# A change to a kernel

A Trainium2 kernel in Tile for eight cores. Each change is traced through the code before it is run; then its result is given, and at the end why.

## The inputs

From the reference program:

~~~python
kernel_name = 'mk_perceiver_d1_seqx_r2_e166c1'
~~~

The reference program's inputs, by name, type and shape, before any split over the cores:

~~~text
x: bfloat16 [4, 128, 512]
ctx_1024: bfloat16 [4, 2048, 512]
L0_xattn_Wq: bfloat16 [512, 512]
L0_xattn_bq: bfloat16 [512]
L0_xattn_Wk: bfloat16 [512, 512]
L0_xattn_bk: bfloat16 [512]
L0_xattn_Wv: bfloat16 [512, 512]
L0_xattn_bv: bfloat16 [512]
L0_xattn_Wo: bfloat16 [512, 512]
L0_xattn_bo: bfloat16 [512]
L0_attn_w_qkv: bfloat16 [1536, 512]
L0_attn_b_qkv: bfloat16 [1536]
L0_ffn_Wr: bfloat16 [512, 8]
L0_ffn_br: bfloat16 [8]
L0_ffn_W1: bfloat16 [8, 512, 1024]
L0_ffn_b1: bfloat16 [8, 1024]
L0_ffn_W2: bfloat16 [8, 1024, 512]
L0_ffn_b2: bfloat16 [8, 512]
~~~

## The kernel

This version passes the check below.

~~~python
import contextlib
import concourse.bass as bass
from concourse import mybir
from concourse.masks import make_identity
from concourse.replica_groups import get_hbm_peer
BF = mybir.dt.bfloat16
FH = mybir.dt.float16
F32 = mybir.dt.float32
I32 = mybir.dt.int32
ALU = mybir.AluOpType
ACTF = mybir.ActivationFunctionType
AX = mybir.AxisListType
ET = mybir.EngineType
EPS = 1e-5
ISQ = 1.0 / (32.0 ** 0.5)
ALL8 = ("core_a", "core_b", "hbm")
G8 = [list(range(8))]
ZHI, ZLO = 1e30, 1e-30
def input_shard_spec():
    return {
        "x": (("core_a", "core_b"), None, None),
        "ctx_1024": (("core_a", "core_b"), "hbm", None),
        "L0_ffn_W1": (ALL8, None, None),
        "L0_ffn_W2": (ALL8, None, None),
        "L0_ffn_b1": (ALL8, None),
        "L0_ffn_b2": (ALL8, None),
    }
def kernel(tc, ins, outs):
    nc = tc.nc
    out = outs[0]
    x, ctx = ins["x"], ins["ctx_1024"]
    with contextlib.ExitStack() as es:
        sb = es.enter_context(tc.sbuf_pool(name="sb", bufs=1))
        wk = es.enter_context(tc.sbuf_pool(name="wk", bufs=3))
        ps = es.enter_context(tc.psum_pool(name="ps", bufs=1))
        def T(shape, dt, name):
            return sb.tile(shape, dt, name=name)
        def W(shape, dt):
            return ps.tile(shape, dt, name="w", tag="w", bufs=3)
        def B(tag, shape, dt):
            return ps.tile(shape, dt, name=tag, tag=tag)
        pid_s = nc.sync.partition_id()
        pid_v = nc.vector.partition_id()
        pid_a = nc.scalar.partition_id()
        x_sb = T([128, 512], BF, "x_sb")
        cx = T([128, 8, 512], BF, "cx")
        wq = T([128, 4, 512], BF, "wq")
        wkk = T([128, 4, 512], BF, "wkk")
        wv = T([128, 4, 512], BF, "wv")
        wo = T([128, 4, 512], BF, "wo")
        wqn = T([128, 12, 512], BF, "wqn")
        xo = T([128, 512], BF, "xo")
        w1 = T([128, 4, 1024], BF, "w1")
        w2 = T([128, 8, 512], BF, "w2")
        wr = T([128, 4, 8], BF, "wr")
        rows = T([1, 5640], BF, "rows")
        def kpn(w):
            return w.rearrange("(k p) n -> p k n", p=128)
        def ctl(eng, a, b):
            eng.dma_start(out=cx[:, a:b, :], in_=ctx[0, 128 * a:128 * b, :].rearrange("(t p) d -> p t d", p=128))
        nc.sync.dma_start(out=x_sb[:], in_=x[0])
        ctl(nc.scalar, 0, 2)
        nc.sync.dma_start(out=wkk[:], in_=kpn(ins["L0_xattn_Wk"]))
        ctl(nc.scalar, 2, 4)
        nc.sync.dma_start(out=wq[:], in_=kpn(ins["L0_xattn_Wq"]))
        nrow = {}
        off = 0
        for nm, src, n in (("bk", ins["L0_xattn_bk"], 512), ("bq", ins["L0_xattn_bq"], 512), ("bv", ins["L0_xattn_bv"], 512)):
            nc.gpsimd.dma_start(out=rows[:, off:off + n], in_=src[:].unsqueeze(0))
            nrow[nm] = (off, n)
            off += n
        nc.sync.dma_start(out=wv[:], in_=kpn(ins["L0_xattn_Wv"]))
        ctl(nc.scalar, 4, 8)
        nc.sync.dma_start(out=wqn[:], in_=ins["L0_attn_w_qkv"].rearrange("(o p) d -> p o d", p=128))
        nc.sync.dma_start(out=wo[:], in_=kpn(ins["L0_xattn_Wo"]))
        jj = pid_s % 2
        nc.sync.dma_start(out=xo[0:64, :], in_=x[0, bass.ds(jj * 64, 64), :])
        nc.sync.dma_start(out=xo[64:128, :], in_=x[0].rearrange("(h j q) d -> j h q d", h=16, j=2)[bass.ds(jj, 1)])
        for nm, src, n in (("bo", ins["L0_xattn_bo"][:].unsqueeze(0), 512), ("bqkv", ins["L0_attn_b_qkv"][:].unsqueeze(0), 1536),
                           ("b1", ins["L0_ffn_b1"][:], 1024), ("b2", ins["L0_ffn_b2"][:], 512), ("br", ins["L0_ffn_br"][:].unsqueeze(0), 8)):
            nc.gpsimd.dma_start(out=rows[:, off:off + n], in_=src)
            nrow[nm] = (off, n)
            off += n
        nc.sync.dma_start(out=w1[:], in_=kpn(ins["L0_ffn_W1"][0]))
        nc.sync.dma_start(out=w2[:], in_=kpn(ins["L0_ffn_W2"][0]))
        nc.sync.dma_start(out=wr[:], in_=kpn(ins["L0_ffn_Wr"]))
        def row(nm, a=0, n=None):
            o, m = nrow[nm]
            return rows[:, o + a:o + a + (m if n is None else n)]
        idf = T([128, 128], F32, "idf")
        make_identity(nc, idf[:])
        idb = T([128, 128], BF, "idb")
        nc.vector.tensor_copy(idb[:], idf[:])
        idh = T([128, 128], FH, "idh")
        nc.vector.tensor_copy(idh[:], idf[:])
        ones = T([1, 128], BF, "ones")
        nc.vector.memset(ones[:], 1.0)
        onec = T([128, 1], BF, "onec")
        nc.vector.memset(onec[:], 1.0)
        mhalf = T([128, 1], F32, "mhalf")
        nc.gpsimd.memset(mhalf[:], -0.5)
        def stats(src, n, o=0):
            st = wk.tile([128, 6], F32, name="st")[o:o + n]
            mv = wk.tile([128, 2], F32, name="mv")[o:o + n]
            rs = wk.tile([128, 1], F32, name="rs")[o:o + n]
            ve = wk.tile([128, 1], F32, name="ve")[o:o + n]
            nc.vector.bn_stats(st, src)
            nc.vector.bn_aggr(mv, st)
            nc.vector.tensor_scalar(ve, mv[:, 1:2], EPS, None, op0=ALU.add)
            nc.gpsimd.tensor_tensor(rs, ve, mhalf[o:o + n, :], op=ALU.pow)
            return mv[:, 0:1], rs
        def ln(src, n, dst, o=0):
            m, rs = stats(src, n, o)
            nc.vector.tensor_scalar(dst, src, m, rs, op0=ALU.subtract, op1=ALU.mult)
            return m, rs
        xn = T([128, 512], FH, "xn")
        ln(x_sb[:], 128, xn[:])
        xnT = T([128, 4, 128], FH, "xnT")
        pt = W([128, 4, 128], FH)
        for k in range(4):
            nc.tensor.transpose(pt[:, k, :], xn[:, k * 128:(k + 1) * 128], idh[:])
        nc.vector.tensor_copy(xnT[:], pt[:])
        bcol = T([128, 2, 4], F32, "bcol")
        pb = W([128, 2, 4], F32)
        for i, nm in enumerate(("bq", "bk")):
            for c in range(4):
                nc.tensor.matmul(pb[:, i, c:c + 1], row(nm, 128 * c, 128), ones[:, 0:1], start=True, stop=True)
        nc.vector.tensor_copy(bcol[:], pb[:])
        qT = T([128, 4, 128], FH, "qT")
        def qproj():
            pq = W([128, 4, 128], F32)
            for c in range(4):
                for k in range(4):
                    nc.tensor.matmul(pq[:, c, :], wq[:, k, c * 128:(c + 1) * 128], xnT[:, k, :], start=(k == 0), stop=(k == 3))
            for c in range(4):
                nc.vector.tensor_scalar(qT[:, c, :], pq[:, c, :], bcol[:, 0, c:c + 1], None, op0=ALU.add)
        cT = T([128, 4, 1024], BF, "cT")
        kT = T([128, 4, 1024], BF, "kT")
        Z = T([128, 8, 4, 4], F32, "Z")
        pv = B("pv", [128, 4, 128], F32)
        def trans(i):
            p = W([128, 4, 128], BF)
            for k in range(4):
                nc.tensor.transpose(p[:, k, :], cx[:, i, k * 128:(k + 1) * 128], idb[:])
            nc.vector.tensor_copy(cT[:, :, i * 128:(i + 1) * 128], p[:])
        def kproj(g):
            for c in range(4):
                p = W([128, 512], F32)
                for k in range(4):
                    nc.tensor.matmul(p[:], wkk[:, k, c * 128:(c + 1) * 128], cT[:, k, g * 512:(g + 1) * 512], start=(k == 0), stop=(k == 3))
                nc.scalar.activation(kT[:, c, g * 512:(g + 1) * 512], p[:], ACTF.Identity, bias=bcol[:, 1, c:c + 1])
        def stile(i, exact=False):
            E = wk.tile([128, 4, 4, 128], BF, name="E")
            scs = [B(f"sc{r}", [128, 4, 128], F32) for r in range(4)]
            for c in range(4):
                for r in range(4):
                    nc.tensor.matmul(scs[r][:, c, :], kT[32 * r:32 * r + 32, c, i * 128:(i + 1) * 128], qT[32 * r:32 * r + 32, c, :], start=True, stop=True)
            for r in range(4):
                if exact:
                    m = wk.tile([128, 4], F32, name="smax")
                    d = wk.tile([128, 4, 128], F32, name="sdif", bufs=1)
                    nc.vector.tensor_reduce(m[:], scs[r][:], axis=AX.X, op=ALU.max)
                    nc.vector.tensor_tensor(d[:], scs[r][:], m[:].unsqueeze(2).broadcast_to([128, 4, 128]), op=ALU.subtract)
                    nc.scalar.activation(E[:, r], d[:], ACTF.Exp, scale=ISQ)
                else:
                    nc.scalar.activation(E[:, r], scs[r][:], ACTF.Exp, scale=ISQ)
            p = W([128, 512], F32)
            for k in range(4):
                nc.tensor.matmul(p[:], cT[:, k, i * 128:(i + 1) * 128], wv[:, k, :], start=(k == 0), stop=False)
            nc.tensor.matmul(p[:], ones[:], row("bv"), start=False, stop=True)
            t1 = wk.tile([128, 4, 4, 64], BF, name="t1")
            nc.vector.tensor_tensor(t1[:], E[:, :, :, 0:64], E[:, :, :, 64:128], op=ALU.add)
            t2 = wk.tile([128, 4, 4, 32], BF, name="t2")
            nc.vector.tensor_tensor(t2[:], t1[:, :, :, 0:32], t1[:, :, :, 32:64], op=ALU.add)
            nc.vector.tensor_reduce(Z[:, i], t2[:], axis=AX.X, op=ALU.add)
            rz = wk.tile([128, 4, 4], F32, name="rz")
            nc.vector.reciprocal(rz[:], Z[:, i])
            vs = wk.tile([128, 4, 4, 32], BF, name="vs")
            nc.vector.tensor_tensor(vs[:], p[:].rearrange("p (c r d) -> p c r d", c=4, r=4), rz[:].rearrange("p r c -> p c r").unsqueeze(3).broadcast_to([128, 4, 4, 32]), op=ALU.mult)
            for c in range(4):
                for r in range(4):
                    nc.tensor.matmul(pv[32 * r:32 * r + 32, c, :], vs[:, c, r, :], E[:, r, c, :], start=(i == 0 and c == 0), stop=(i == 7), tile_position=(0, 32 * r), skip_group_check=True)
        for i in range(4):
            trans(i)
        kproj(0)
        qproj()
        for i in range(4):
            stile(i)
            trans(4 + i)
        kproj(1)
        for i in range(4, 8):
            stile(i)
        wrf = T([128, 4, 8], F32, "wrf")
        nc.gpsimd.tensor_copy(wrf[:], wr[:])
        iot = T([64, 8], F32, "iot")
        nc.gpsimd.iota(iot[:], pattern=[[1, 8]], base=0, channel_multiplier=0, allow_small_or_imprecise_dtypes=True)
        du = T([64, 16], F32, "du")
        dt4 = T([64, 4], F32, "dt4")
        m16 = T([128, 16], F32, "m16")
        sel = T([128, 4, 4, 16], BF, "sel")
        nc.gpsimd.memset(sel[:], 0.0)
        zz = T([128, 2], F32, "zz")
        nc.vector.tensor_reduce(zz[:, 0:1], Z[:].rearrange("p a b c -> p (a b c)"), axis=AX.X, op=ALU.max)
        nc.vector.tensor_reduce(zz[:, 1:2], Z[:].rearrange("p a b c -> p (a b c)"), axis=AX.X, op=ALU.min)
        zb = T([128, 1], F32, "zb")
        nc.vector.tensor_scalar(zb[:], zz[:, 0:1], ZHI, None, op0=ALU.is_gt)
        bad = T([128, 1], BF, "bad")
        nc.vector.scalar_tensor_tensor(bad[:], zz[:, 1:2], ZLO, zb[:], op0=ALU.is_lt, op1=ALU.add)
        pf = W([1, 1], F32)
        nc.tensor.matmul(pf[:], bad[:], onec[:], start=True, stop=True)
        fl = T([1, 1], I32, "fl")
        nc.vector.tensor_scalar(fl[:], pf[:], 0.5, None, op0=ALU.is_gt)
        flv = nc.values_load(fl[0:1, 0:1], engines=(ET.PE, ET.DVE, ET.Activation), min_val=0, max_val=1)
        with tc.If(flv != 0):
            for i in range(8):
                stile(i, exact=True)
        aS = T([128, 2, 4, 128], BF, "aS")
        aO = T([128, 2, 4, 128], BF, "aO")
        aR = T([128, 2, 4, 128], BF, "aR")
        def evac(dst, ja, jv):
            for z in range(2):
                pvr = pv[:].rearrange("p c (h j q) -> p c h j q", j=2, q=4)
                d1 = dst[:, z, :, 0:64]
                d2 = dst[:, z, :, 64:128].rearrange("p c (h q) -> p c h q", q=4)
                if z == 0:
                    nc.scalar.copy(d1, pv[:, :, bass.ds(ja * 64, 64)])
                    nc.scalar.copy(d2, pvr[:, :, :, bass.ds(ja, 1), :].rearrange("p c h j q -> p c h (j q)"))
                else:
                    nc.vector.tensor_tensor(d1, pv[:, :, bass.ds(jv * 64, 64)], dst[:, 0, :, 0:64], op=ALU.subtract)
                    nc.vector.tensor_tensor(d2, pvr[:, :, :, bass.ds(jv, 1), :].rearrange("p c h j q -> p c h (j q)"), dst[:, 0, :, 64:128].rearrange("p c (h q) -> p c h q", q=4), op=ALU.subtract)
        evac(aS, (pid_a + 1) % 2, (pid_v + 1) % 2)
        wT = T([128, 4, 1536], BF, "wT")
        with tc.collective(replica_groups=G8, shared_outs=[aR[:]], sems=1, alternate_barrier_sems=True) as cc:
            (sem,) = cc.sems
            for arm in tc.SwitchCoreId([ET.Pool], n=128):
                peer = get_hbm_peer(arm.pa)
                cc.remote_dma(aR[:], aS[:], remote_sem=sem, pid=peer.peer_pid, routing_id=peer.peer_routing_id, dma_engine_mask=peer.peer_dma_mask)
            cc.wait_inc(sem, 16, acquire=[aR[:]])
        evac(aO, pid_a % 2, pid_v % 2)
        X1 = B("sc0", [128, 512], F32)
        nc.tensor.matmul(X1[:], idb[:], xo[:], start=True, stop=False, skip_group_check=True)
        nc.tensor.matmul(X1[:], ones[:], row("bo"), start=False, stop=False, skip_group_check=True)
        for z in range(2):
            for c in range(4):
                nc.tensor.matmul(X1[:], aO[:, z, c, :], wo[:, c, :], start=False, stop=False, skip_group_check=True)
        def wtrans(o):
            p = W([128, 4, 128], BF)
            for k in range(4):
                nc.tensor.transpose(p[:, k, :], wqn[:, o, k * 128:(k + 1) * 128], idb[:])
            if o % 2 == 0:
                nc.scalar.copy(wT[:, :, o * 128:(o + 1) * 128], p[:])
            else:
                nc.vector.tensor_copy(wT[:, :, o * 128:(o + 1) * 128], p[:])
        for o in range(6):
            wtrans(o)
        with tc.high_priority():
            for z in range(2):
                for c in range(4):
                    nc.tensor.matmul(X1[:], aR[:, z, c, :], wo[:, c, :], start=False, stop=(z == 1 and c == 3), skip_group_check=True)
            h1 = T([64, 512], BF, "h1")
            ln(X1[0:64, :], 64, h1[:])
        for o in range(6, 12):
            wtrans(o)
        hT = T([128, 4, 64], BF, "hT")
        p = W([128, 4, 64], BF)
        for k in range(4):
            nc.tensor.transpose(p[:, k, :], h1[:, k * 128:(k + 1) * 128], idb[0:64, 0:64])
        nc.vector.tensor_copy(hT[:], p[:])
        qk2 = T([128, 2, 2, 2, 64], BF, "qk2")
        for hf in range(2):
            p = W([128, 2, 2, 64], F32)
            for qk in range(2):
                for c2 in range(2):
                    o = 4 * qk + 2 * hf + c2
                    nc.tensor.matmul(p[:, qk, c2, :], row("bqkv", 128 * o, 128), ones[:, 0:64], start=True, stop=False)
                    for k in range(4):
                        nc.tensor.matmul(p[:, qk, c2, :], wT[:, k, o * 128:(o + 1) * 128], hT[:, k, :], start=False, stop=(k == 3))
            if hf == 0:
                nc.vector.tensor_copy(qk2[:, hf], p[:])
            else:
                nc.scalar.copy(qk2[:, hf], p[:])
        va = T([64, 512], BF, "va")
        p = W([64, 512], F32)
        nc.tensor.matmul(p[:], ones[:, 0:64], row("bqkv", 1024, 512), start=True, stop=False)
        for k in range(4):
            nc.tensor.matmul(p[:], hT[:, k, :], wT[:, k, 1024:1536], start=False, stop=(k == 3))
        nc.scalar.copy(va[:], p[:])
        P = T([128, 4, 2, 64], BF, "P")
        m2 = T([128, 4, 2], F32, "m2")
        rs2 = T([128, 4, 2], F32, "rs2")
        Pn = T([128, 4, 2, 64], BF, "Pn")
        for r in range(4):
            sc = B("pv" if r == 0 else f"sc{r}", [128, 2, 64], F32)
            for c in range(4):
                half = c % 2
                nc.tensor.matmul(sc[64 * half:64 * half + 64, c // 2, :], qk2[32 * r:32 * r + 32, c // 2, 0, c % 2, :], qk2[32 * r:32 * r + 32, c // 2, 1, c % 2, :], start=True, stop=True, tile_position=(32 * r, 64 * half), skip_group_check=True)
            nc.vector.tensor_reduce(m2[:, r, :], sc[:], axis=AX.X, op=ALU.max)
            ssb = wk.tile([128, 2, 64], F32, name="ssb")
            nc.vector.tensor_tensor(ssb[:], sc[:], m2[:, r, :].unsqueeze(2).broadcast_to([128, 2, 64]), op=ALU.subtract)
            nc.scalar.activation(P[:, r], ssb[:], ACTF.Exp, scale=ISQ)
            nc.vector.tensor_reduce(rs2[:, r, :], P[:, r], axis=AX.X, op=ALU.add)
            nc.vector.reciprocal(rs2[:, r, :], rs2[:, r, :])
            nc.vector.tensor_tensor(Pn[:, r], P[:, r], rs2[:, r, :].unsqueeze(2).broadcast_to([128, 2, 64]), op=ALU.mult)
        PT = T([64, 8, 128], BF, "PT")
        for hf in range(2):
            p = W([64, 4, 128], BF)
            for r2 in range(2):
                for cc2 in range(2):
                    nc.tensor.transpose(p[:, r2 * 2 + cc2, :], Pn[:, 2 * hf + r2, cc2, :], idb[:])
            if hf == 0:
                nc.scalar.copy(PT[:, 0:4, :], p[:])
            else:
                nc.vector.tensor_copy(PT[:, 4:8, :], p[:])
        oT = T([32, 4, 4, 64], BF, "oT")
        for hf in range(2):
            p = W([32, 2, 4, 64], F32)
            for r2 in range(2):
                for c in range(4):
                    r = 2 * hf + r2
                    h = 4 * c + r
                    nc.tensor.matmul(p[:, r2, c, :], va[:, 32 * h:32 * h + 32], PT[:, r * 2 + c // 2, 64 * (c % 2):64 * (c % 2) + 64], start=True, stop=True, skip_group_check=True)
            if hf == 0:
                nc.scalar.copy(oT[:, 0:2], p[:])
            else:
                nc.vector.tensor_copy(oT[:, 2:4], p[:])
        oX = T([32, 16, 4, 4, 4], BF, "oX")
        nc.vector.tensor_copy(oX[:, 0:8], oT[:].rearrange("d r c (q u) -> d u c r q", u=16)[:, 0:8])
        nc.gpsimd.tensor_copy(oX[:, 8:16], oT[:].rearrange("d r c (q u) -> d u c r q", u=16)[:, 8:16])
        for u in range(16):
            nc.tensor.matmul(X1[64:128, 32 * u:32 * u + 32], oX[:, u].rearrange("d c r q -> d (c r q)"), idb[0:32, 0:32], start=False, stop=True, tile_position=(0, 64), skip_group_check=True)
        t16 = T([128, 512], BF, "t16")
        mu2, rs_2 = ln(X1[64:128, :], 64, t16[64:128, :], 64)
        tT = T([128, 256], BF, "tT")
        p = W([128, 4, 64], BF)
        for k in range(4):
            nc.tensor.transpose(p[:, k, :], t16[64:128, k * 128:(k + 1) * 128], idb[64:128, 64:128])
        nc.vector.tensor_copy(tT[:], p[:].rearrange("p k t -> p (k t)"))
        tA = T([128, 8, 256], BF, "tA")
        with tc.collective(replica_groups=G8, shared_outs=[tA[:]], sems=1) as cc:
            (sem,) = cc.sems
            inc = cc.remote_dma_broadcast_einops(tA[:], tT[:], remote_sem=sem, repeat="R p f -> S p R f")
            cc.wait_inc(sem, inc, acquire=[tA[:]])
        t32 = T([128, 512], F32, "t32")
        nc.vector.tensor_scalar(t32[64:128, :], X1[64:128, :], mu2, rs_2, op0=ALU.subtract, op1=ALU.mult)
        p = W([128, 4, 64], F32)
        for k in range(4):
            nc.tensor.transpose(p[:, k, :], t32[64:128, k * 128:(k + 1) * 128], idf[64:128, 64:128])
        tTf = T([128, 4, 64], F32, "tTf")
        nc.vector.tensor_copy(tTf[:], p[:])
        p = W([64, 8], F32)
        nc.tensor.matmul(p[:], ones[:, 0:64], row("br"), start=True, stop=False, skip_group_check=True)
        for k in range(4):
            nc.tensor.matmul(p[:], tTf[:, k, :], wrf[:, k, :], start=False, stop=(k == 3), skip_group_check=True)
        lg = T([64, 8], F32, "lg")
        nc.vector.tensor_copy(lg[:], p[:])
        mx = T([64, 8], F32, "mx")
        ix = T([64, 8], mybir.dt.uint32, "ix")
        nc.vector.max(mx[:], lg[:])
        nc.vector.max_index(ix[:], mx[:], lg[:])
        ixf = T([64, 1], F32, "ixf")
        nc.vector.tensor_copy(ixf[:], ix[:, 0:1])
        ex = T([64, 8], F32, "ex")
        nc.vector.tensor_scalar(ex[:], lg[:], mx[:, 0:1], None, op0=ALU.subtract)
        nc.scalar.activation(ex[:], ex[:], ACTF.Exp)
        se = T([64, 1], F32, "se")
        nc.vector.tensor_reduce(se[:], ex[:], axis=AX.X, op=ALU.add)
        nc.vector.reciprocal(se[:], se[:])
        Gt = T([64, 8], F32, "Gt")
        nc.vector.tensor_scalar(Gt[:], iot[:], ixf[:], se[:], op0=ALU.is_equal, op1=ALU.mult)
        GA = T([64, 8, 8], F32, "GA")
        with tc.collective(replica_groups=G8, shared_outs=[GA[:]], sems=1) as cc:
            (sem,) = cc.sems
            inc = cc.remote_dma_broadcast_einops(GA[:], Gt[:], remote_sem=sem, repeat="R p f -> S p R f")
            cc.wait_inc(sem, inc, acquire=[GA[:]])
        nc.vector.tensor_reduce(du[:], idf[0:64, 0:64].rearrange("p (t u) -> p u t", u=16), axis=AX.X, op=ALU.add)
        nc.vector.tensor_reduce(dt4[:], idf[0:64, 0:64].rearrange("p (t u) -> p t u", u=16), axis=AX.X, op=ALU.add)
        nc.vector.tensor_reduce(m16[:], idf[:].rearrange("p (r u) -> p u r", u=16), axis=AX.X, op=ALU.add)
        for t in range(4):
            nc.gpsimd.tensor_copy(sel[:, t, t, :], m16[:])
        pb1 = W([128, 8], F32)
        for m in range(8):
            nc.tensor.matmul(pb1[:, m:m + 1], row("b1", 128 * m, 128), ones[:, 0:1], start=True, stop=True)
        b1f = T([128, 8], F32, "b1f")
        nc.vector.tensor_copy(b1f[:], pb1[:])
        hm = T([128, 8, 512], BF, "hm")
        ftags = ["pv", "sc1", "sc2", "sc3"]
        for m in range(8):
            p = B(ftags[m % 4], [128, 512], F32)
            for k in range(4):
                rhs = tA[:].rearrange("p R (k t u) -> p k t R u", k=4, t=4)[:, k]
                nc.tensor.matmul(p[:], w1[:, k, m * 128:(m + 1) * 128], rhs, start=(k == 0), stop=(k == 3))
            if m % 2 == 0:
                nc.scalar.activation(hm[:, m, :], p[:], ACTF.Relu, bias=b1f[:, m:m + 1])
            else:
                nc.vector.tensor_scalar(hm[:, m, :], p[:], b1f[:, m:m + 1], 0.0, op0=ALU.add, op1=ALU.max)
        L = T([64, 8, 16], F32, "L")
        nc.vector.tensor_tensor(L[:], GA[:, :, bass.ds(pid_v, 1)].broadcast_to([64, 8, 16]), du[:].unsqueeze(1).broadcast_to([64, 8, 16]), op=ALU.mult)
        p = W([128, 4], F32)
        nc.tensor.matmul(p[:], L[:].rearrange("p a b -> p (a b)"), dt4[:], start=True, stop=True)
        g = T([128, 4], F32, "g")
        nc.vector.tensor_copy(g[:], p[:])
        ys = T([128, 4, 512], BF, "ys")
        rb = T([128, 4, 512], BF, "rb")
        of = T([128, 512], BF, "of")
        oa = T([64, 8, 512], BF, "oa")
        with tc.collective(replica_groups=G8, shared_outs=[rb[:], oa[:]], sems=4) as cc:
            pieces = [(0, 2), (2, 3), (3, 4)]
            incs = []
            for (a, b), sem in zip(pieces, cc.sems[:3]):
                for tt in range(a, b):
                    p = B(ftags[tt], [128, 512], F32)
                    nc.tensor.matmul(p[:], ones[:], row("b2"), start=True, stop=False)
                    for m in range(8):
                        nc.tensor.matmul(p[:], hm[:, m, tt * 128:(tt + 1) * 128], w2[:, m, :], start=False, stop=(m == 7))
                    nc.vector.tensor_scalar(ys[:, tt, 0:256], p[:, 0:256], g[:, tt:tt + 1], None, op0=ALU.mult)
                    nc.scalar.activation(ys[:, tt, 256:512], p[:, 256:512], ACTF.Copy, scale=g[:, tt:tt + 1])
                incs.append(cc.remote_dma_broadcast_einops(rb[:, a:b, :], ys[:, a:b, :], remote_sem=sem, rearrange="R (S u) t n -> S (R u) t n", sizes={"u": 16}))
            for (a, b), sem, inc in zip(pieces, cc.sems[:3], incs):
                cc.wait_inc(sem, inc, acquire=[rb[:, a:b, :]])
                for tt in range(a, b):
                    nc.tensor.matmul(X1[64:128, :], sel[:, tt].rearrange("p a b -> p (a b)"), rb[:, tt, :], start=False, stop=True, tile_position=(0, 64), skip_group_check=True)
            nc.vector.tensor_copy(of[64:128, 0:256], X1[64:128, 0:256])
            nc.scalar.copy(of[64:128, 256:512], X1[64:128, 256:512])
            sem = cc.sems[3]
            inc = cc.remote_dma_broadcast_einops(oa[:], of[64:128, :], remote_sem=sem, repeat="R p f -> S p R f")
            cc.wait_inc(sem, inc, acquire=[oa[:]])
        for b in range(4):
            for j in range(2):
                eng = (nc.sync, nc.scalar)[j]
                eng.dma_start(out=out[b].rearrange("(h j q) d -> j h q d", j=2, q=4)[j], in_=oa[:, 2 * b + j, :])
~~~

## The check

Each version is built for the chip and then run in the instruction-level simulator with its race detector on. The run must end, and the outputs must be finite and agree with the reference within bounds. A version can fail by a data race, a semaphore race, a deadlock, NaN or inf, wrong values, a read of memory that it has not written, or a refusal by the build. The simulator fills memory that was never written with NaN and refuses most reads of bytes that still belong to an earlier tile. Tile gives a tile its slot at its first write; tiles of one tag take their slots in the order in which the code first writes them, while other ready work may be reordered; a deadlock over slots is found when the kernel is built.

## Change 1, to the kernel above

~~~diff
--- before.py
+++ after.py
@@ -42,6 +42,33 @@
         pid_s = nc.sync.partition_id()
         pid_v = nc.vector.partition_id()
         pid_a = nc.scalar.partition_id()
+        wz = T([128, 512], BF, "wz")
+        nc.vector.memset(wz[:], 0.0)
+        onesq = T([128, 128], BF, "onesq")
+        nc.vector.memset(onesq[:], 1.0)
+        idf = T([128, 128], F32, "idf")
+        make_identity(nc, idf[:])
+        mhalf = T([128, 1], F32, "mhalf")
+        nc.gpsimd.memset(mhalf[:], -0.5)
+        brow = T([128, 4, 512], BF, "brow")
+        nc.gpsimd.memset(brow[:], 0.0)
+        idb = T([128, 128], BF, "idb")
+        nc.vector.tensor_copy(idb[:], idf[:])
+        idh = T([128, 128], FH, "idh")
+        nc.vector.tensor_copy(idh[:], idf[:])
+        iot = T([64, 8], F32, "iot")
+        nc.gpsimd.iota(iot[:], pattern=[[1, 8]], base=0, channel_multiplier=0, allow_small_or_imprecise_dtypes=True)
+        pj = T([128, 4], F32, "pj")
+        nc.vector.tensor_copy(pj[0:64, 0:1], iot[:, bass.ds(pid_v, 1)])
+        nc.vector.tensor_copy(pj[0:64, 1:2], iot[:, bass.ds(pid_v % 2, 1)])
+        nc.vector.tensor_copy(pj[0:64, 2:3], iot[:, bass.ds((pid_v + 1) % 2, 1)])
+        pja = T([64, 2], F32, "pja")
+        nc.scalar.copy(pja[:, 0:1], iot[:, bass.ds(pid_a % 2, 1)])
+        nc.scalar.copy(pja[:, 1:2], iot[:, bass.ds((pid_a + 1) % 2, 1)])
+        def warm(n, w=512):
+            pw = W([128, 512], F32)
+            for _ in range(n):
+                nc.tensor.matmul(pw[:, 0:w], wz[:, 0:128], wz[:, 0:w], start=True, stop=True)
         x_sb = T([128, 512], BF, "x_sb")
         cx = T([128, 8, 512], BF, "cx")
         wq = T([128, 4, 512], BF, "wq")
@@ -53,147 +80,152 @@
         w1 = T([128, 4, 1024], BF, "w1")
         w2 = T([128, 8, 512], BF, "w2")
         wr = T([128, 4, 8], BF, "wr")
-        rows = T([1, 5640], BF, "rows")
+        rows = T([1, 3080], BF, "rows")
         def kpn(w):
             return w.rearrange("(k p) n -> p k n", p=128)
         def ctl(eng, a, b):
             eng.dma_start(out=cx[:, a:b, :], in_=ctx[0, 128 * a:128 * b, :].rearrange("(t p) d -> p t d", p=128))
+        nrow = {}
+        def ldrow(eng, nm, src, o):
+            eng.dma_start(out=rows[:, o:o + src.shape[-1]], in_=src)
+            nrow[nm] = o
         nc.sync.dma_start(out=x_sb[:], in_=x[0])
         ctl(nc.scalar, 0, 2)
         nc.sync.dma_start(out=wkk[:], in_=kpn(ins["L0_xattn_Wk"]))
         ctl(nc.scalar, 2, 4)
+        ldrow(nc.sync, "bk", ins["L0_xattn_bk"][:].unsqueeze(0), 0)
+        ldrow(nc.sync, "bq", ins["L0_xattn_bq"][:].unsqueeze(0), 512)
         nc.sync.dma_start(out=wq[:], in_=kpn(ins["L0_xattn_Wq"]))
-        nrow = {}
-        off = 0
-        for nm, src, n in (("bk", ins["L0_xattn_bk"], 512), ("bq", ins["L0_xattn_bq"], 512), ("bv", ins["L0_xattn_bv"], 512)):
-            nc.gpsimd.dma_start(out=rows[:, off:off + n], in_=src[:].unsqueeze(0))
-            nrow[nm] = (off, n)
-            off += n
         nc.sync.dma_start(out=wv[:], in_=kpn(ins["L0_xattn_Wv"]))
-        ctl(nc.scalar, 4, 8)
+        nc.sync.dma_start(out=brow[0:1, 0, :], in_=ins["L0_xattn_bv"][:].unsqueeze(0))
+        ctl(nc.sync, 4, 6)
+        ctl(nc.sync, 6, 8)
         nc.sync.dma_start(out=wqn[:], in_=ins["L0_attn_w_qkv"].rearrange("(o p) d -> p o d", p=128))
         nc.sync.dma_start(out=wo[:], in_=kpn(ins["L0_xattn_Wo"]))
         jj = pid_s % 2
         nc.sync.dma_start(out=xo[0:64, :], in_=x[0, bass.ds(jj * 64, 64), :])
         nc.sync.dma_start(out=xo[64:128, :], in_=x[0].rearrange("(h j q) d -> j h q d", h=16, j=2)[bass.ds(jj, 1)])
-        for nm, src, n in (("bo", ins["L0_xattn_bo"][:].unsqueeze(0), 512), ("bqkv", ins["L0_attn_b_qkv"][:].unsqueeze(0), 1536),
-                           ("b1", ins["L0_ffn_b1"][:], 1024), ("b2", ins["L0_ffn_b2"][:], 512), ("br", ins["L0_ffn_br"][:].unsqueeze(0), 8)):
-            nc.gpsimd.dma_start(out=rows[:, off:off + n], in_=src)
-            nrow[nm] = (off, n)
-            off += n
+        nc.sync.dma_start(out=brow[0:1, 1, :], in_=ins["L0_xattn_bo"][:].unsqueeze(0))
+        nc.sync.dma_start(out=brow[0:1, 2, :], in_=ins["L0_attn_b_qkv"][1024:1536].unsqueeze(0))
+        nc.sync.dma_start(out=brow[0:1, 3, :], in_=ins["L0_ffn_b2"][:])
+        ldrow(nc.sync, "bqk", ins["L0_attn_b_qkv"][0:1024].unsqueeze(0), 1024)
+        ldrow(nc.sync, "b1", ins["L0_ffn_b1"][:], 2048)
+        ldrow(nc.sync, "br", ins["L0_ffn_br"][:].unsqueeze(0), 3072)
         nc.sync.dma_start(out=w1[:], in_=kpn(ins["L0_ffn_W1"][0]))
         nc.sync.dma_start(out=w2[:], in_=kpn(ins["L0_ffn_W2"][0]))
         nc.sync.dma_start(out=wr[:], in_=kpn(ins["L0_ffn_Wr"]))
-        def row(nm, a=0, n=None):
-            o, m = nrow[nm]
-            return rows[:, o + a:o + a + (m if n is None else n)]
-        idf = T([128, 128], F32, "idf")
-        make_identity(nc, idf[:])
-        idb = T([128, 128], BF, "idb")
-        nc.vector.tensor_copy(idb[:], idf[:])
-        idh = T([128, 128], FH, "idh")
-        nc.vector.tensor_copy(idh[:], idf[:])
-        ones = T([1, 128], BF, "ones")
-        nc.vector.memset(ones[:], 1.0)
-        onec = T([128, 1], BF, "onec")
-        nc.vector.memset(onec[:], 1.0)
-        mhalf = T([128, 1], F32, "mhalf")
-        nc.gpsimd.memset(mhalf[:], -0.5)
-        def stats(src, n, o=0):
+        def row(nm, a, n):
+            o = nrow[nm]
+            return rows[:, o + a:o + a + n]
+        def cols(nm, n, name):
+            t = T([128, n], F32, name)
+            pb = W([128, n], F32)
+            for c in range(n):
+                nc.tensor.matmul(pb[:, c:c + 1], row(nm, 128 * c, 128), onesq[0:1, 0:1], start=True, stop=True)
+            nc.vector.tensor_copy(t[:], pb[:])
+            return t
+        def ln(src, n, dst, o=0):
             st = wk.tile([128, 6], F32, name="st")[o:o + n]
             mv = wk.tile([128, 2], F32, name="mv")[o:o + n]
             rs = wk.tile([128, 1], F32, name="rs")[o:o + n]
-            ve = wk.tile([128, 1], F32, name="ve")[o:o + n]
             nc.vector.bn_stats(st, src)
             nc.vector.bn_aggr(mv, st)
-            nc.vector.tensor_scalar(ve, mv[:, 1:2], EPS, None, op0=ALU.add)
-            nc.gpsimd.tensor_tensor(rs, ve, mhalf[o:o + n, :], op=ALU.pow)
+            nc.gpsimd.tensor_scalar(rs, mv[:, 1:2], EPS, -0.5, op0=ALU.add, op1=ALU.pow)
+            nc.vector.tensor_scalar(dst, src, mv[:, 0:1], rs, op0=ALU.subtract, op1=ALU.mult)
             return mv[:, 0:1], rs
-        def ln(src, n, dst, o=0):
-            m, rs = stats(src, n, o)
-            nc.vector.tensor_scalar(dst, src, m, rs, op0=ALU.subtract, op1=ALU.mult)
-            return m, rs
+        warm(12)
         xn = T([128, 512], FH, "xn")
         ln(x_sb[:], 128, xn[:])
         xnT = T([128, 4, 128], FH, "xnT")
-        pt = W([128, 4, 128], FH)
-        for k in range(4):
-            nc.tensor.transpose(pt[:, k, :], xn[:, k * 128:(k + 1) * 128], idh[:])
-        nc.vector.tensor_copy(xnT[:], pt[:])
-        bcol = T([128, 2, 4], F32, "bcol")
-        pb = W([128, 2, 4], F32)
-        for i, nm in enumerate(("bq", "bk")):
-            for c in range(4):
-                nc.tensor.matmul(pb[:, i, c:c + 1], row(nm, 128 * c, 128), ones[:, 0:1], start=True, stop=True)
-        nc.vector.tensor_copy(bcol[:], pb[:])
         qT = T([128, 4, 128], FH, "qT")
-        def qproj():
-            pq = W([128, 4, 128], F32)
-            for c in range(4):
-                for k in range(4):
-                    nc.tensor.matmul(pq[:, c, :], wq[:, k, c * 128:(c + 1) * 128], xnT[:, k, :], start=(k == 0), stop=(k == 3))
-            for c in range(4):
-                nc.vector.tensor_scalar(qT[:, c, :], pq[:, c, :], bcol[:, 0, c:c + 1], None, op0=ALU.add)
         cT = T([128, 4, 1024], BF, "cT")
         kT = T([128, 4, 1024], BF, "kT")
         Z = T([128, 8, 4, 4], F32, "Z")
         pv = B("pv", [128, 4, 128], F32)
+        wT = T([128, 4, 1536], BF, "wT")
         def trans(i):
             p = W([128, 4, 128], BF)
             for k in range(4):
                 nc.tensor.transpose(p[:, k, :], cx[:, i, k * 128:(k + 1) * 128], idb[:])
             nc.vector.tensor_copy(cT[:, :, i * 128:(i + 1) * 128], p[:])
-        def kproj(g):
-            for c in range(4):
-                p = W([128, 512], F32)
-                for k in range(4):
-                    nc.tensor.matmul(p[:], wkk[:, k, c * 128:(c + 1) * 128], cT[:, k, g * 512:(g + 1) * 512], start=(k == 0), stop=(k == 3))
-                nc.scalar.activation(kT[:, c, g * 512:(g + 1) * 512], p[:], ACTF.Identity, bias=bcol[:, 1, c:c + 1])
-        def stile(i, exact=False):
-            E = wk.tile([128, 4, 4, 128], BF, name="E")
+        def wtrans(o):
+            p = W([128, 4, 128], BF)
+            for k in range(4):
+                nc.tensor.transpose(p[:, k, :], wqn[:, o, k * 128:(k + 1) * 128], idb[:])
+            if o % 3 < 2:
+                nc.scalar.copy(wT[:, :, o * 128:(o + 1) * 128], p[:])
+            else:
+                nc.vector.tensor_copy(wT[:, :, o * 128:(o + 1) * 128], p[:])
+        def kproj(g, c):
+            p = W([128, 512], F32)
+            for k in range(4):
+                nc.tensor.matmul(p[:], wkk[:, k, c * 128:(c + 1) * 128], cT[:, k, g * 512:(g + 1) * 512], start=(k == 0), stop=(k == 3))
+            nc.scalar.activation(kT[:, c, g * 512:(g + 1) * 512], p[:], ACTF.Identity, bias=bkc[:, c:c + 1])
+        def scores(i):
             scs = [B(f"sc{r}", [128, 4, 128], F32) for r in range(4)]
             for c in range(4):
                 for r in range(4):
-                    nc.tensor.matmul(scs[r][:, c, :], kT[32 * r:32 * r + 32, c, i * 128:(i + 1) * 128], qT[32 * r:32 * r + 32, c, :], start=True, stop=True)
-            for r in range(4):
-                if exact:
-                    m = wk.tile([128, 4], F32, name="smax")
-                    d = wk.tile([128, 4, 128], F32, name="sdif", bufs=1)
-                    nc.vector.tensor_reduce(m[:], scs[r][:], axis=AX.X, op=ALU.max)
-                    nc.vector.tensor_tensor(d[:], scs[r][:], m[:].unsqueeze(2).broadcast_to([128, 4, 128]), op=ALU.subtract)
-                    nc.scalar.activation(E[:, r], d[:], ACTF.Exp, scale=ISQ)
-                else:
-                    nc.scalar.activation(E[:, r], scs[r][:], ACTF.Exp, scale=ISQ)
+                    nc.tensor.matmul(scs[r][:, c, :], kT[32 * r:32 * r + 32, c, bass.ds(i * 128, 128)], qT[32 * r:32 * r + 32, c, :], start=True, stop=True)
+            return scs
+        def vproj(i):
             p = W([128, 512], F32)
             for k in range(4):
-                nc.tensor.matmul(p[:], cT[:, k, i * 128:(i + 1) * 128], wv[:, k, :], start=(k == 0), stop=False)
-            nc.tensor.matmul(p[:], ones[:], row("bv"), start=False, stop=True)
+                nc.tensor.matmul(p[:], cT[:, k, bass.ds(i * 128, 128)], wv[:, k, :], start=(k == 0), stop=False)
+            nc.tensor.matmul(p[:], onesq[:], brow[:, 0, :], start=False, stop=True)
+            return p
+        def zv(E, p, z):
             t1 = wk.tile([128, 4, 4, 64], BF, name="t1")
-            nc.vector.tensor_tensor(t1[:], E[:, :, :, 0:64], E[:, :, :, 64:128], op=ALU.add)
+            nc.vector.tensor_tensor(t1[:, 0:2], E[:, 0:2, :, 0:64], E[:, 0:2, :, 64:128], op=ALU.add)
+            nc.gpsimd.tensor_tensor(t1[:, 2:4], E[:, 2:4, :, 0:64], E[:, 2:4, :, 64:128], op=ALU.add)
             t2 = wk.tile([128, 4, 4, 32], BF, name="t2")
             nc.vector.tensor_tensor(t2[:], t1[:, :, :, 0:32], t1[:, :, :, 32:64], op=ALU.add)
-            nc.vector.tensor_reduce(Z[:, i], t2[:], axis=AX.X, op=ALU.add)
+            nc.vector.tensor_reduce(z, t2[:], axis=AX.X, op=ALU.add)
             rz = wk.tile([128, 4, 4], F32, name="rz")
-            nc.vector.reciprocal(rz[:], Z[:, i])
+            nc.vector.reciprocal(rz[:], z)
             vs = wk.tile([128, 4, 4, 32], BF, name="vs")
             nc.vector.tensor_tensor(vs[:], p[:].rearrange("p (c r d) -> p c r d", c=4, r=4), rz[:].rearrange("p r c -> p c r").unsqueeze(3).broadcast_to([128, 4, 4, 32]), op=ALU.mult)
+            return vs
+        def pvm(E, vs, first, last):
             for c in range(4):
                 for r in range(4):
-                    nc.tensor.matmul(pv[32 * r:32 * r + 32, c, :], vs[:, c, r, :], E[:, r, c, :], start=(i == 0 and c == 0), stop=(i == 7), tile_position=(0, 32 * r), skip_group_check=True)
+                    nc.tensor.matmul(pv[32 * r:32 * r + 32, c, :], vs[:, c, r, :], E[:, r, c, :], start=(first and c == 0), stop=last, tile_position=(0, 32 * r), skip_group_check=True)
         for i in range(4):
             trans(i)
-        kproj(0)
-        qproj()
-        for i in range(4):
-            stile(i)
-            trans(4 + i)
-        kproj(1)
+        bkc = cols("bk", 4, "bkc")
+        bqc = cols("bq", 4, "bqc")
+        for c in range(4):
+            kproj(0, c)
+        pt = W([128, 4, 128], FH)
+        for k in range(4):
+            nc.tensor.transpose(pt[:, k, :], xn[:, k * 128:(k + 1) * 128], idh[:])
+        nc.vector.tensor_copy(xnT[:], pt[:])
+        pq = W([128, 4, 128], F32)
+        for c in range(4):
+            for k in range(4):
+                nc.tensor.matmul(pq[:, c, :], wq[:, k, c * 128:(c + 1) * 128], xnT[:, k, :], start=(k == 0), stop=(k == 3))
+        nc.vector.tensor_tensor(qT[:], pq[:], bqc[:].unsqueeze(2).broadcast_to([128, 4, 128]), op=ALU.add)
+        extra = {0: [lambda: trans(4), lambda: trans(5)], 1: [lambda: trans(6), lambda: trans(7)],
+                 2: [lambda: kproj(1, 0), lambda: kproj(1, 1)], 3: [lambda: kproj(1, 2), lambda: kproj(1, 3)]}
         for i in range(4, 8):
-            stile(i)
+            extra[i] = [lambda o=o: wtrans(o) for o in range(3 * (i - 4), 3 * (i - 4) + 3)]
+        prev = None
+        for i in range(8):
+            E = wk.tile([128, 4, 4, 128], BF, name="E")
+            scs = scores(i)
+            for r in range(4):
+                nc.scalar.activation(E[:, r], scs[r][:], ACTF.Exp, scale=ISQ)
+            p = vproj(i)
+            vs = zv(E, p, Z[:, i])
+            if prev is not None:
+                pvm(*prev, first=(i == 1), last=False)
+            for f in extra[i]:
+                f()
+            prev = (E, vs)
+        pvm(*prev, first=False, last=True)
+        bqkc = cols("bqk", 8, "bqkc")
+        b1f = cols("b1", 8, "b1f")
         wrf = T([128, 4, 8], F32, "wrf")
         nc.gpsimd.tensor_copy(wrf[:], wr[:])
-        iot = T([64, 8], F32, "iot")
-        nc.gpsimd.iota(iot[:], pattern=[[1, 8]], base=0, channel_multiplier=0, allow_small_or_imprecise_dtypes=True)
         du = T([64, 16], F32, "du")
         dt4 = T([64, 4], F32, "dt4")
         m16 = T([128, 16], F32, "m16")
@@ -207,13 +239,24 @@
         bad = T([128, 1], BF, "bad")
         nc.vector.scalar_tensor_tensor(bad[:], zz[:, 1:2], ZLO, zb[:], op0=ALU.is_lt, op1=ALU.add)
         pf = W([1, 1], F32)
-        nc.tensor.matmul(pf[:], bad[:], onec[:], start=True, stop=True)
+        nc.tensor.matmul(pf[:], bad[:], onesq[:, 0:1], start=True, stop=True)
         fl = T([1, 1], I32, "fl")
         nc.vector.tensor_scalar(fl[:], pf[:], 0.5, None, op0=ALU.is_gt)
-        flv = nc.values_load(fl[0:1, 0:1], engines=(ET.PE, ET.DVE, ET.Activation), min_val=0, max_val=1)
+        flv = nc.values_load(fl[0:1, 0:1], engines=(ET.PE, ET.DVE, ET.Activation, ET.Pool, ET.SP), min_val=0, max_val=1)
         with tc.If(flv != 0):
-            for i in range(8):
-                stile(i, exact=True)
+            nc.tensor.matmul(pv[:].rearrange("p a b -> p (a b)"), wz[:, 0:128], wz[:], start=True, stop=False, skip_group_check=True)
+            with tc.For_i(0, 8) as i:
+                scs = scores(i)
+                E = wk.tile([128, 4, 4, 128], BF, name="E")
+                for r in range(4):
+                    m = wk.tile([128, 4], F32, name="smax")
+                    d = wk.tile([128, 4, 128], F32, name="sdif", bufs=1)
+                    nc.vector.tensor_reduce(m[:], scs[r][:], axis=AX.X, op=ALU.max)
+                    nc.vector.tensor_tensor(d[:], scs[r][:], m[:].unsqueeze(2).broadcast_to([128, 4, 128]), op=ALU.subtract)
+                    nc.scalar.activation(E[:, r], d[:], ACTF.Exp, scale=ISQ)
+                p = vproj(i)
+                zx = wk.tile([128, 4, 4], F32, name="zx")
+                pvm(E, zv(E, p, zx[:]), False, False)
         aS = T([128, 2, 4, 128], BF, "aS")
         aO = T([128, 2, 4, 128], BF, "aO")
         aR = T([128, 2, 4, 128], BF, "aR")
@@ -229,7 +272,6 @@
                     nc.vector.tensor_tensor(d1, pv[:, :, bass.ds(jv * 64, 64)], dst[:, 0, :, 0:64], op=ALU.subtract)
                     nc.vector.tensor_tensor(d2, pvr[:, :, :, bass.ds(jv, 1), :].rearrange("p c h j q -> p c h (j q)"), dst[:, 0, :, 64:128].rearrange("p c (h q) -> p c h q", q=4), op=ALU.subtract)
         evac(aS, (pid_a + 1) % 2, (pid_v + 1) % 2)
-        wT = T([128, 4, 1536], BF, "wT")
         with tc.collective(replica_groups=G8, shared_outs=[aR[:]], sems=1, alternate_barrier_sems=True) as cc:
             (sem,) = cc.sems
             for arm in tc.SwitchCoreId([ET.Pool], n=128):
@@ -239,95 +281,84 @@
         evac(aO, pid_a % 2, pid_v % 2)
         X1 = B("sc0", [128, 512], F32)
         nc.tensor.matmul(X1[:], idb[:], xo[:], start=True, stop=False, skip_group_check=True)
-        nc.tensor.matmul(X1[:], ones[:], row("bo"), start=False, stop=False, skip_group_check=True)
+        nc.tensor.matmul(X1[:], onesq[:], brow[:, 1, :], start=False, stop=False, skip_group_check=True)
         for z in range(2):
             for c in range(4):
                 nc.tensor.matmul(X1[:], aO[:, z, c, :], wo[:, c, :], start=False, stop=False, skip_group_check=True)
-        def wtrans(o):
-            p = W([128, 4, 128], BF)
-            for k in range(4):
-                nc.tensor.transpose(p[:, k, :], wqn[:, o, k * 128:(k + 1) * 128], idb[:])
-            if o % 2 == 0:
-                nc.scalar.copy(wT[:, :, o * 128:(o + 1) * 128], p[:])
-            else:
-                nc.vector.tensor_copy(wT[:, :, o * 128:(o + 1) * 128], p[:])
-        for o in range(6):
-            wtrans(o)
-        with tc.high_priority():
-            for z in range(2):
-                for c in range(4):
-                    nc.tensor.matmul(X1[:], aR[:, z, c, :], wo[:, c, :], start=False, stop=(z == 1 and c == 3), skip_group_check=True)
-            h1 = T([64, 512], BF, "h1")
-            ln(X1[0:64, :], 64, h1[:])
-        for o in range(6, 12):
-            wtrans(o)
+        for z in range(2):
+            for c in range(4):
+                nc.tensor.matmul(X1[:], aR[:, z, c, :], wo[:, c, :], start=False, stop=(z == 1 and c == 3), skip_group_check=True)
+        h1 = T([64, 512], BF, "h1")
+        ln(X1[0:64, :], 64, h1[:])
+        warm(10)
         hT = T([128, 4, 64], BF, "hT")
         p = W([128, 4, 64], BF)
         for k in range(4):
             nc.tensor.transpose(p[:, k, :], h1[:, k * 128:(k + 1) * 128], idb[0:64, 0:64])
         nc.vector.tensor_copy(hT[:], p[:])
-        qk2 = T([128, 2, 2, 2, 64], BF, "qk2")
+        qk2 = [T([128, 2, 2, 64], BF, f"qk2{hf}") for hf in range(2)]
         for hf in range(2):
             p = W([128, 2, 2, 64], F32)
             for qk in range(2):
                 for c2 in range(2):
                     o = 4 * qk + 2 * hf + c2
-                    nc.tensor.matmul(p[:, qk, c2, :], row("bqkv", 128 * o, 128), ones[:, 0:64], start=True, stop=False)
                     for k in range(4):
-                        nc.tensor.matmul(p[:, qk, c2, :], wT[:, k, o * 128:(o + 1) * 128], hT[:, k, :], start=False, stop=(k == 3))
-            if hf == 0:
-                nc.vector.tensor_copy(qk2[:, hf], p[:])
-            else:
-                nc.scalar.copy(qk2[:, hf], p[:])
+                        nc.tensor.matmul(p[:, qk, c2, :], wT[:, k, o * 128:(o + 1) * 128], hT[:, k, :], start=(k == 0), stop=(k == 3))
+            nc.vector.tensor_tensor(qk2[hf][:], p[:], bqkc[:].rearrange("p (q f c) -> p f q c", q=2, f=2)[:, hf].unsqueeze(3).broadcast_to([128, 2, 2, 64]), op=ALU.add)
         va = T([64, 512], BF, "va")
         p = W([64, 512], F32)
-        nc.tensor.matmul(p[:], ones[:, 0:64], row("bqkv", 1024, 512), start=True, stop=False)
-        for k in range(4):
-            nc.tensor.matmul(p[:], hT[:, k, :], wT[:, k, 1024:1536], start=False, stop=(k == 3))
+        for k in range(4):
+            nc.tensor.matmul(p[:], hT[:, k, :], wT[:, k, 1024:1536], start=(k == 0), stop=False)
+        nc.tensor.matmul(p[:], onesq[:, 0:64], brow[:, 2, :], start=False, stop=True)
         nc.scalar.copy(va[:], p[:])
-        P = T([128, 4, 2, 64], BF, "P")
-        m2 = T([128, 4, 2], F32, "m2")
-        rs2 = T([128, 4, 2], F32, "rs2")
-        Pn = T([128, 4, 2, 64], BF, "Pn")
-        for r in range(4):
-            sc = B("pv" if r == 0 else f"sc{r}", [128, 2, 64], F32)
-            for c in range(4):
-                half = c % 2
-                nc.tensor.matmul(sc[64 * half:64 * half + 64, c // 2, :], qk2[32 * r:32 * r + 32, c // 2, 0, c % 2, :], qk2[32 * r:32 * r + 32, c // 2, 1, c % 2, :], start=True, stop=True, tile_position=(32 * r, 64 * half), skip_group_check=True)
-            nc.vector.tensor_reduce(m2[:, r, :], sc[:], axis=AX.X, op=ALU.max)
-            ssb = wk.tile([128, 2, 64], F32, name="ssb")
-            nc.vector.tensor_tensor(ssb[:], sc[:], m2[:, r, :].unsqueeze(2).broadcast_to([128, 2, 64]), op=ALU.subtract)
-            nc.scalar.activation(P[:, r], ssb[:], ACTF.Exp, scale=ISQ)
-            nc.vector.tensor_reduce(rs2[:, r, :], P[:, r], axis=AX.X, op=ALU.add)
-            nc.vector.reciprocal(rs2[:, r, :], rs2[:, r, :])
-            nc.vector.tensor_tensor(Pn[:, r], P[:, r], rs2[:, r, :].unsqueeze(2).broadcast_to([128, 2, 64]), op=ALU.mult)
-        PT = T([64, 8, 128], BF, "PT")
+        PTs = []
         for hf in range(2):
-            p = W([64, 4, 128], BF)
+            pp = W([64, 4, 128], BF)
             for r2 in range(2):
-                for cc2 in range(2):
-                    nc.tensor.transpose(p[:, r2 * 2 + cc2, :], Pn[:, 2 * hf + r2, cc2, :], idb[:])
+                r = 2 * hf + r2
+                sc = B("pv" if r == 0 else f"sc{r}", [128, 2, 64], F32)
+                for c in range(4):
+                    half = c % 2
+                    nc.tensor.matmul(sc[64 * half:64 * half + 64, c // 2, :], qk2[c // 2][32 * r:32 * r + 32, 0, c % 2, :], qk2[c // 2][32 * r:32 * r + 32, 1, c % 2, :], start=True, stop=True, tile_position=(32 * r, 64 * half), skip_group_check=True)
+                m2 = wk.tile([128, 2], F32, name="m2", bufs=4)
+                P = wk.tile([128, 2, 64], BF, name="P", bufs=4)
+                nc.vector.tensor_reduce(m2[:], sc[:], axis=AX.X, op=ALU.max)
+                nm2 = wk.tile([128, 2], F32, name="nm2", bufs=4)
+                nc.vector.tensor_scalar(nm2[:], m2[:], -ISQ, None, op0=ALU.mult)
+                rs2 = wk.tile([128, 2], F32, name="rs2", bufs=4)
+                for c2 in range(2):
+                    nc.scalar.activation(P[:, c2, :], sc[:, c2, :], ACTF.Exp, scale=ISQ, bias=nm2[:, c2:c2 + 1], accum_out=rs2[:, c2:c2 + 1])
+                rr2 = wk.tile([128, 2], F32, name="rr2", bufs=4)
+                nc.vector.reciprocal(rr2[:], rs2[:])
+                Pn = wk.tile([128, 2, 64], BF, name="Pn", bufs=4)
+                nc.vector.tensor_tensor(Pn[:], P[:], rr2[:].unsqueeze(2).broadcast_to([128, 2, 64]), op=ALU.mult)
+                for c2 in range(2):
+                    nc.tensor.transpose(pp[:, r2 * 2 + c2, :], Pn[:, c2, :], idb[:])
+            PT = T([64, 4, 128], BF, f"PT{hf}")
             if hf == 0:
-                nc.scalar.copy(PT[:, 0:4, :], p[:])
+                nc.scalar.copy(PT[:], pp[:])
             else:
-                nc.vector.tensor_copy(PT[:, 4:8, :], p[:])
-        oT = T([32, 4, 4, 64], BF, "oT")
+                nc.vector.tensor_copy(PT[:], pp[:])
+            PTs.append(PT)
+        oX = [T([32, 16, 4, 2, 4], BF, f"oX{hf}") for hf in range(2)]
         for hf in range(2):
-            p = W([32, 2, 4, 64], F32)
+            p = W([32, 4, 2, 64], F32)
             for r2 in range(2):
                 for c in range(4):
                     r = 2 * hf + r2
                     h = 4 * c + r
-                    nc.tensor.matmul(p[:, r2, c, :], va[:, 32 * h:32 * h + 32], PT[:, r * 2 + c // 2, 64 * (c % 2):64 * (c % 2) + 64], start=True, stop=True, skip_group_check=True)
-            if hf == 0:
-                nc.scalar.copy(oT[:, 0:2], p[:])
-            else:
-                nc.vector.tensor_copy(oT[:, 2:4], p[:])
-        oX = T([32, 16, 4, 4, 4], BF, "oX")
-        nc.vector.tensor_copy(oX[:, 0:8], oT[:].rearrange("d r c (q u) -> d u c r q", u=16)[:, 0:8])
-        nc.gpsimd.tensor_copy(oX[:, 8:16], oT[:].rearrange("d r c (q u) -> d u c r q", u=16)[:, 8:16])
+                    nc.tensor.matmul(p[:, c, r2, :], va[:, 32 * h:32 * h + 32], PTs[hf][:, r2 * 2 + c // 2, 64 * (c % 2):64 * (c % 2) + 64], start=True, stop=True, skip_group_check=True)
+            src = p[:].rearrange("d c r (q u) -> d u c r q", u=16)
+            for c in range(4):
+                if hf == 0:
+                    nc.scalar.copy(oX[hf][:, :, c], src[:, :, c])
+                else:
+                    nc.vector.tensor_copy(oX[hf][:, :, c], src[:, :, c])
+        oC = T([32, 16, 4, 4, 4], BF, "oC")
+        for hf in range(2):
+            nc.vector.tensor_copy(oC[:, :, :, 2 * hf:2 * hf + 2, :], oX[hf][:])
         for u in range(16):
-            nc.tensor.matmul(X1[64:128, 32 * u:32 * u + 32], oX[:, u].rearrange("d c r q -> d (c r q)"), idb[0:32, 0:32], start=False, stop=True, tile_position=(0, 64), skip_group_check=True)
+            nc.tensor.matmul(X1[64:128, 32 * u:32 * u + 32], oC[:, u].rearrange("d c r q -> d (c r q)"), idb[0:32, 0:32], start=False, stop=True, tile_position=(0, 64), skip_group_check=True)
         t16 = T([128, 512], BF, "t16")
         mu2, rs_2 = ln(X1[64:128, :], 64, t16[64:128, :], 64)
         tT = T([128, 256], BF, "tT")
@@ -348,7 +379,7 @@
         tTf = T([128, 4, 64], F32, "tTf")
         nc.vector.tensor_copy(tTf[:], p[:])
         p = W([64, 8], F32)
-        nc.tensor.matmul(p[:], ones[:, 0:64], row("br"), start=True, stop=False, skip_group_check=True)
+        nc.tensor.matmul(p[:], onesq[0:1, 0:64], row("br", 0, 8), start=True, stop=False, skip_group_check=True)
         for k in range(4):
             nc.tensor.matmul(p[:], tTf[:, k, :], wrf[:, k, :], start=False, stop=(k == 3), skip_group_check=True)
         lg = T([64, 8], F32, "lg")
@@ -377,11 +408,6 @@
         nc.vector.tensor_reduce(m16[:], idf[:].rearrange("p (r u) -> p u r", u=16), axis=AX.X, op=ALU.add)
         for t in range(4):
             nc.gpsimd.tensor_copy(sel[:, t, t, :], m16[:])
-        pb1 = W([128, 8], F32)
-        for m in range(8):
-            nc.tensor.matmul(pb1[:, m:m + 1], row("b1", 128 * m, 128), ones[:, 0:1], start=True, stop=True)
-        b1f = T([128, 8], F32, "b1f")
-        nc.vector.tensor_copy(b1f[:], pb1[:])
         hm = T([128, 8, 512], BF, "hm")
         ftags = ["pv", "sc1", "sc2", "sc3"]
         for m in range(8):
@@ -409,7 +435,7 @@
             for (a, b), sem in zip(pieces, cc.sems[:3]):
                 for tt in range(a, b):
                     p = B(ftags[tt], [128, 512], F32)
-                    nc.tensor.matmul(p[:], ones[:], row("b2"), start=True, stop=False)
+                    nc.tensor.matmul(p[:], onesq[:], brow[:, 3, :], start=True, stop=False)
                     for m in range(8):
                         nc.tensor.matmul(p[:], hm[:, m, tt * 128:(tt + 1) * 128], w2[:, m, :], start=False, stop=(m == 7))
                     nc.vector.tensor_scalar(ys[:, tt, 0:256], p[:, 0:256], g[:, tt:tt + 1], None, op0=ALU.mult)
~~~

### Trace

1. The hunks in order.
   - Constants move to the top. New: `wz`, `onesq`, `brow`, `pj`, `pja`, `warm` (tag "w").
   - `rows` shrinks to 3080. Bias loads move from the Pool queue to SP.
   - `row` and `ln` are rewritten, and `cols` is new. `stile` is split into `scores`, `vproj`, `zv`, `pvm`, with tags sc0–sc3, "w", pv, E, t1, t2, rz, vs.
   - The main loop is pipelined by one tile, with `extra` work between tiles.
   - The `tc.If` body becomes a `For_i`, and the flag is loaded on five engines.
   - `wT`/`wtrans` move earlier, and the bias rows for bo, v and b2 become `brow` matmuls.
   - Self-attention is split into `qk2[hf]`, `PTs`, `oX[hf]`, `oC`. `b1f` comes from `cols`.

2. Constants and names. `ones` and `onec` disappear. Their uses were bv, bo, the qkv rows, br, b1, b2, the two column biases and `pf`. Each is now `onesq[...]` or is removed, so no stale name is left. `mhalf`, `pj` and `pja` are written but never read. `pj[64:128]` and column 3 stay unwritten, and nothing reads them. `iot[:, bass.ds(pid_v, 1)]` indexes 0..7 of 8 columns, after the iota that now precedes it.

3. Does `brow` feed unwritten bytes into a K=128 matmul? `nc.gpsimd.memset(brow[:], 0.0)` writes all 128 partitions. The DMAs then write row 0 of slots 0 (bv), 1 (bo), 2 (v bias) and 3 (b2). `onesq[:]` is all 1.0, so every output row gets bias + 127 zeros. The memset and the DMAs touch the same tile on Pool and SP; Tile adds that write-after-write wait, and a read-after-write one for PE. The values are right.

4. Row offsets: bk 0–511, bq 512–1023, bqk 1024–2047, b1 2048–3071, br 3072–3079. The end is 3080, the tile width. `src.shape[-1]` is 1024 for `ins["L0_ffn_b1"][:]` and 8 for br. No overlap.

5. `cols("bk", 4, ...)`: K=1, M=128, N=1 into column c, each a complete `start=True` matmul. The Trainium skill's PSUM page says the first matmul's flag clears bits over the bank, not data, so earlier columns survive. `bkc` is assigned before the first `kproj` call, so the closure resolves.

6. `ln`: Pool computes (var + 1e-5)^-0.5 with add and pow, all operands in SBUF. The third call uses partitions 64:128 throughout. Tags st, mv, rs have three buffers and three calls, so `mu2` and `rs_2` still live when `t32` reads them.

7. Pipelined loop. i=0: scores(0), exps, vproj(0), zv; no pvm; then trans(4), trans(5). i=1: the same for tile 1, `pvm(E0, first=True)`, then trans(6), trans(7). i=2: pvm of tile 1, kproj(1,0..1). i=3: kproj(1,2..3). i=4: scores(4) reads kT columns 512..639, whose four c blocks are then all written. vproj(4) reads cT tile 4, written at i=0. i=7 runs wtrans(9..11), then `pvm(..., last=True)`. `wtrans` covers 3×4 = 12 values of o.

8. Can this order deadlock on slots? sc0–sc3 have one buffer; scores(i+1) needs the four exps of i, which need nothing later. Two E tiles are alive in three slots. Tag "w" has three: vproj's p is freed by the vs multiply, before the extras' tiles need a fourth slot, and each of those is freed by its own copy. The `warm` tile has no reader and ends with its last matmul. `pp` is first written by the first transpose, and no other "w" tile is first written while it lives. No cycle appears. The banks are 3 + 1 + 4 = 8.

9. pv flags: `start=(first and c == 0)` for r=0..3 clears one quadrant each, as the column offset is 32*r. Blocks c=1..3 of that trip then find clear bits and overwrite; later trips add. The delayed order does not alter this.

10. `zv`: DVE writes t1[:, 0:2] and Pool t1[:, 2:4], both from bf16 SBUF. t2 on DVE reads both halves, so Tile makes it wait for Pool. Disjoint halves do not race.

11. Fallback: does the loop corrupt pv? The `wz` matmul with `start=True` writes zeros to all 512 columns and 128 partitions and sets the bits; eight trips of `pvm(..., False, False)` then add. `bass.ds(i * 128, 128)` reaches 896..1023 of 1024. Pool and SP now load `flv`, which matches a loop back edge that is an all-engine barrier, and a Pool instruction inside `zv`. Whether a builder check objects to `For_i` under `If` is not decided by the printed lines; nothing shown forbids it. In the branch, `E` is declared after `scores`, but slots go by first write.

12. qk2: `bqkc` as (q f c) has index 4q + 2f + c, equal to `o = 4 * qk + 2 * hf + c2`. The sliced view is [128, 2, 2], broadcast to 64, one PSUM and one SBUF input. `qk2[c // 2][..., c % 2, :]` is block c. Correct.

13. Softmax: exp(ISQ·s − ISQ·max) with bias `nm2` [128,1] equals the old formula. `accum_out` is fp32 per c2; both columns of rs2 are written before `reciprocal`. The ScalarE page lists an accumulator output summed along the free dimension. No overflow, since the exponent is at most zero.

14. Is the head order kept? For r=3, c=2: hf=1, r2=1, PTs[1] slot 1*2+1 = 3, columns 0:64, from Pn c2=1, half 0, which is c=2. p is [32, 4, 2, 64] fp32, 2 KiB, one bank. `src[:, :, c]` and `oX[hf][:, :, c]` are both [32, 16, 2, 4]. `oC[:, :, :, 2:4, :]` takes r=2,3. Thus `oC[:, u]` in (c r q) order is what the old `oX[:, u]` held. X1 columns are unchanged.

15. X1: the removed `high_priority` only affected order. The aO, aR and oC additions remain one chain after `start=True`; the oC matmuls write the same bank whose rows 0:64 `ln` reads, and Tile serializes two engines on one bank of one tile. `aR` is read after its `cc.wait_inc`.

16. `b1f` is now computed before the flag from loaded rows, with column m as before. Space grows by roughly 15 KiB in a total well under 208 KiB; a sum is not needed.

17. Weighing: no step found a wrong index, missing writer or cycle. The riskiest new access is the dynamically indexed `For_i` inside `If`, closed on values by the zeroing matmul and on engines by the five-engine `values_load`. A builder refusal there is the leftover risk. The forecast is a pass.

Verdict before the run: it passes the check (chance of passing: 75 in 100).

### Result

The version was refused by the build.

~~~text
AssertionError: tensor_scalar on nc.gpsimd: op0=add and op1=pow must each be one of bypass, add, subtract, mult, max, min, is_equal, is_gt, is_ge, is_le, is_lt, the Pool engine's TENSOR_SCALAR op set (neuron-cc: NCC_IXCG966 "Instruction engine check failed (Pool)"; a bit-vector op pair is a Vector-engine-only form there, NCC_IBIR766). not_equal and the bit-vector ops run on nc.vector.tensor_scalar; divide, pow, mod and abs_max on neither engine's tensor_scalar
~~~

## Why change 1 failed

Another version passed the same check. Against the failing version (the hunks that bear on the fault; 5 others are left out):

~~~diff
--- before.py
+++ after.py
@@ -130,7 +130,9 @@
             rs = wk.tile([128, 1], F32, name="rs")[o:o + n]
             nc.vector.bn_stats(st, src)
             nc.vector.bn_aggr(mv, st)
-            nc.gpsimd.tensor_scalar(rs, mv[:, 1:2], EPS, -0.5, op0=ALU.add, op1=ALU.pow)
+            ve = wk.tile([128, 1], F32, name="ve")[o:o + n]
+            nc.vector.tensor_scalar(ve, mv[:, 1:2], EPS, None, op0=ALU.add)
+            nc.gpsimd.tensor_tensor(rs, ve, mhalf[o:o + n, :], op=ALU.pow)
             nc.vector.tensor_scalar(dst, src, mv[:, 0:1], rs, op0=ALU.subtract, op1=ALU.mult)
             return mv[:, 0:1], rs
         warm(12)
~~~

The build stops at a rule on which ops an instruction may take, not at an ordering fault. In `ln`, the change folds two instructions into one: `nc.gpsimd.tensor_scalar(rs, mv[:, 1:2], EPS, -0.5, op0=ALU.add, op1=ALU.pow)`.

The message lists the ops that Pool's `tensor_scalar` may take: bypass, add, subtract, mult, max, min and five comparisons. `add` is on the list and `pow` is not, so the pair is refused. The rule comes from the message. The message adds that `pow` is allowed on neither engine's `tensor_scalar`, so moving the line to `nc.vector` would meet the same rule.

The line is reached at the first call, `ln(x_sb[:], 128, xn[:])`, whatever the data.

The printed hunk of the repair removes it. The add becomes `nc.vector.tensor_scalar(ve, mv[:, 1:2], EPS, None, op0=ALU.add)`. The power becomes `nc.gpsimd.tensor_tensor(rs, ve, mhalf[o:o + n, :], op=ALU.pow)`, with the exponent read from a tile of -0.5. This is the form of the first kernel, which built. It is a cure: the same (var + EPS)^-0.5 is computed with instructions that the builder takes.

The five other hunks are left out as not bearing on the fault. Whether the build would have objected to anything later in the failing version is not run.

On a chip. The build refuses this version, so no program exists and nothing reaches a chip.

The trace in hindsight. Step 6 went wrong. It read the new line as "Pool computes (var + 1e-5)^-0.5 with add and pow, all operands in SBUF" and closed on memory placement and buffer counts. That `pow` is a legal second op of a Pool `tensor_scalar` was assumed.

The diff held the warning. It removes `nc.gpsimd.tensor_tensor(rs, ve, mhalf[o:o + n, :], op=ALU.pow)`, which spent a whole tile, `mhalf`, to hold a constant -0.5, and a separate Vector add before it. Step 2 even noted that `mhalf` is now "written but never read". That showed the instruction form had changed while the passing code proved `pow` only for `tensor_tensor`. The printed code makes the line suspect; the op list itself stands in the message.

Step 17 put the leftover build risk on `For_i` inside `If`; the message names another line, and the printed hunk does not show whether the repair keeps that loop. Step 16's growth of "roughly 15 KiB" is also wrong, though nothing turns on it: per partition `brow` adds 4 KiB and `wz` 1 KiB, `rows` gives back 5 KiB, and `oC` takes the 2 KiB that `oT` held, so by the printed shapes the total hardly grows.

To carry over. When a change fuses two instructions into one `tensor_scalar` on Pool, check each op against the set that this instruction takes on that engine; an op accepted in Pool's `tensor_tensor`, as `pow` was here, is no evidence for it.
